# A change to a kernel

A Trainium2 kernel in Tile for eight cores. Each change is traced through the code before it is run; then its result is given, and at the end why.

## The kernel

This version passes the check below.

~~~python
from contextlib import ExitStack
import ml_dtypes
import numpy as np
import concourse.bass as bass
from concourse import mybir
F32 = mybir.dt.float32
BF = mybir.dt.bfloat16
I32 = mybir.dt.int32
ACT = mybir.ActivationFunctionType
ALU = mybir.AluOpType
AX = mybir.AxisListType
PSUM = bass.MemoryType.PSUM
ET = mybir.EngineType
EPS = 1e-5
RANKS = ("core_a", "core_b", "hbm")
SCALE = float(1.0 / np.sqrt(8.0))
SAFE = 40.0
def input_shard_spec():
    rows = (RANKS, None)
    spec = {"L0_attn_x": (RANKS, None, None)}
    for k in ("attn_wq", "attn_wk", "attn_wv", "attn_wo", "attn_w1", "attn_w2", "attn_w3", "ffn_h1_w", "ffn_h2_w", "ffn_w3_w"):
        spec["L0_" + k] = rows
    for k in ("ffn_h1_s", "ffn_h2_s", "ffn_w3_s"):
        spec["L0_" + k] = (RANKS,)
    return spec
def _const_table():
    p = np.arange(128)
    dk = p % 8
    pos = np.arange(512, dtype=np.float64)
    ang = pos[None, :] / np.power(10000.0, 2.0 * (dk // 2) / 8.0)[:, None]
    cos = np.cos(ang)
    sin = np.sin(ang) * np.where(dk % 2 == 0, -1.0, 1.0)[:, None]
    jm = ((p // 8) % 4)[:, None] == np.repeat(np.arange(4), 256)[None, :]
    return np.concatenate([cos, sin, jm], axis=1).astype(np.float32).astype(ml_dtypes.bfloat16)
def kernel(tc, ins, outs):
    nc = tc.nc
    I = {k[3:]: v[tuple(slice(None) for _ in v.shape)] for k, v in ins.items()}
    out = outs[0][:, :, :]
    ctab_d = nc.inline_tensor(_const_table(), name="ctab")
    with tc.tile_pool(name="sb", bufs=1) as sb, tc.tile_pool(name="wk", bufs=3) as wk, tc.tile_pool(
        name="pp", bufs=14
    ) as pp, ExitStack() as stack:
        P = {}
        def psum_phase(i, m):
            stack.close()
            P["m"] = m
            P["ps"] = stack.enter_context(tc.tile_pool(name=f"ps{i}", bufs=2, space=PSUM, reuse_waits="tile"))
        def s_tile(name):
            return P["ps"].tile([128, 2, 512], F32, name=name, tag="s", bufs=2)
        def m_tile(shape, name, dt=F32):
            return P["ps"].tile(shape, dt, name=name, tag="m", bufs=P["m"])
        psum_phase(1, 3)
        xb = sb.tile([128, 4, 128], BF, name="xb")
        def load_x(g, eng):
            eng.dma_start(out=xb[:, 2 * g : 2 * g + 2, :], in_=I["attn_x"][0, 256 * g : 256 * g + 256].rearrange("(t p) d -> p t d", p=128))
        def load_rows(name, key, eng):
            t = sb.tile([128, 4, I[key].shape[1]], BF, name=name)
            eng.dma_start(out=t[:], in_=I[key].rearrange("(p c) d -> p c d", c=4))
            return t
        def load_vec(name, key, c, eng):
            t = sb.tile([I[key].shape[0] // c, c], BF, name=name)
            eng.dma_start(out=t[:], in_=I[key].rearrange("(p c) -> p c", c=c))
            return t
        dum = sb.tile([128, 512], BF, name="dum")
        nc.vector.memset(dum[:], 0.0)
        ident = sb.tile([128, 128], BF, name="ident")
        nc.vector.memset(ident[:], 1.0)
        nc.gpsimd.affine_select(out=ident[:], in_=ident[:], compare_op=ALU.is_equal, fill=0.0, base=0, pattern=[[1, 128]], channel_multiplier=-1)
        neghalf = sb.tile([128, 8], F32, name="neghalf")
        nc.vector.memset(neghalf[:], -0.5)
        vaug = sb.tile([128, 4, 16, 9], BF, name="vaug")
        def load_plain(name, key, eng):
            t = sb.tile(list(I[key].shape), BF, name=name)
            eng.dma_start(out=t[:], in_=I[key])
            return t
        load_x(0, nc.sync)
        fw1 = load_rows("fw1", "ffn_w1_w", nc.scalar)
        s1b = load_vec("s1b", "ffn_w1_s", 4, nc.gpsimd)
        fw2 = load_rows("fw2", "ffn_w2_w", nc.scalar)
        fh1 = load_plain("fh1", "ffn_h1_w", nc.sync)
        t1b = load_vec("t1b", "ffn_h1_s", 1, nc.gpsimd)
        s2b = load_vec("s2b", "ffn_w2_s", 4, nc.gpsimd)
        load_x(1, nc.sync)
        fh2 = load_plain("fh2", "ffn_h2_w", nc.sync)
        t2b = load_vec("t2b", "ffn_h2_s", 1, nc.gpsimd)
        gw1 = load_plain("gw1", "attn_w1", nc.sync)
        gw3 = load_plain("gw3", "attn_w3", nc.sync)
        fw3 = load_plain("fw3", "ffn_w3_w", nc.sync)
        gw2 = load_plain("gw2", "attn_w2", nc.sync)
        aw = sb.tile([16, 4, 128], BF, name="aw")
        for i, k in enumerate(("wq", "wk", "wv", "wo")):
            nc.sync.dma_start(out=aw[:, i, :], in_=I["attn_" + k])
        ctab = sb.tile([128, 2048], BF, name="ctab_sb")
        nc.sync.dma_start(out=ctab[:], in_=ctab_d[:, :])
        cosT = ctab[:, 0:512]
        sinT = ctab[:, 512:1024]
        jmask = ctab[:, 1024:2048].rearrange("p (j q) -> p j q", j=4)
        tiny = sb.tile([128, 2], F32, name="tiny")
        nc.vector.memset(tiny[:], 0.0)
        def preload(fn):
            return nc.scalar.activation(tiny[:, 1:2], tiny[:, 0:1], fn)
        w1T = sb.tile([128, 4, 128], BF, name="w1T")
        w2T = sb.tile([128, 4, 128], BF, name="w2T")
        GW = ((64, 4), (64, 6), (16, 14))
        my = [sb.tile([128, m, n], BF, name=f"my{i}") for i, (m, n) in enumerate(GW)]
        ev = [sb.tile([128, 8, m * n], BF, name=f"ev{i}") for i, (m, n) in enumerate(GW)]
        full = [e[:].rearrange("p r (o c) -> p (r o) c", c=n) for e, (m, n) in zip(ev, GW)]
        def h1T(k, c):
            return full[0][:, 128 * c : 128 * c + 128, k]
        def h2T(k, c):
            return full[1][:, 128 * c : 128 * c + 128, k]
        def g1T(c):
            return full[1][:, 128 * c : 128 * c + 128, 4]
        def g3T(c):
            return full[1][:, 128 * c : 128 * c + 128, 5]
        def w3T(k):
            return full[2][:, :, k]
        def g2T(k):
            return full[2][:, :, 4 + k]
        woT = full[2][:, :, 8]
        awT = [full[2][:, :, 9 + i] for i in range(5)]
        def fw1T(c):
            return w1T[:, c, :]
        def fw2T(c):
            return w2T[:, c, :]
        def dcopy(o, i):
            nc.vector.tensor_copy(o, i)
        def acopy(o, i):
            nc.scalar.copy(o, i)
        def transposes(blocks, name):
            pt = m_tile([128, len(blocks), 128], name, BF)
            for i, b in enumerate(blocks):
                nc.tensor.transpose(pt[:, i, :], in_=b, identity=ident[:])
            return pt
        def stats(src, name):
            T = len(src)
            st = wk.tile([128, T, 6], F32, name="st" + name, tag="st")
            mv = wk.tile([128, T, 2], F32, name="mv" + name, tag="mv")
            for i, s in enumerate(src):
                nc.vector.bn_stats(st[:, i, :], s)
                nc.vector.bn_aggr(mv[:, i, :], st[:, i, :])
            return mv
        def rsqrt(src_ap, n, name):
            r = wk.tile([128, n], F32, name="r" + name, tag="rs")
            nc.gpsimd.tensor_tensor(r[:], src_ap, neghalf[:, 0:n], op=ALU.pow)
            return r
        def to_T(xn, n, dst, evac):
            pt = transposes([xn[:, i, :] for i in range(n)], "ptT")
            evac(dst, pt[:].rearrange("p a b -> p (a b)"))
        def layernorm_T(src, n, name, dst, evac):
            mv = stats(src, name)
            ve = wk.tile([128, n], F32, name="ve" + name, tag="ve")
            nc.vector.tensor_scalar(ve[:], mv[:, :, 1], EPS, None, op0=ALU.add)
            r = rsqrt(ve[:], n, name)
            xn = wk.tile([128, n, 128], BF, name="xn" + name, tag="xn")
            for i in range(n):
                nc.vector.tensor_scalar(xn[:, i, :], src[i], mv[:, i, 0:1], r[:, i : i + 1], op0=ALU.subtract, op1=ALU.mult)
            to_T(xn, n, dst, evac)
        def gate_mm(wa, wb, xT, W, c0, cols, tag, name):
            nch = cols // W
            p = s_tile("pg" + name) if cols == 512 else m_tile([128, 2, cols], "pg" + name)
            for a, w in enumerate((wa, wb)):
                for c in range(nch):
                    nc.tensor.matmul(p[:, a, c * W : c * W + W], lhsT=w(c0 + c), rhs=xT, start=True, stop=True)
            return p
        def flat(ap):
            return ap.rearrange("p c w -> p (c w)")
        def gate_silu(p, dst, W, c0, cols, name):
            sl = wk.tile([128, cols], BF, name="sl" + name, tag="sl")
            nc.scalar.activation(sl[:], p[:, 0, :], ACT.Silu)
            nc.vector.tensor_tensor(flat(dst[:, c0 : c0 + cols // W, :]), p[:, 1, :], sl[:], op=ALU.mult)
        def gate_tanh(p, dst, W, c0, cols, name):
            th = wk.tile([128, cols], F32, name="th" + name, tag="th")
            nc.scalar.activation(th[:], p[:, 0, :], ACT.Tanh, scale=0.5)
            u = wk.tile([128, cols], F32, name="u" + name, tag="u")
            nc.vector.scalar_tensor_tensor(u[:], th[:], 1.0, p[:, 0, :], op0=ALU.add, op1=ALU.mult)
            nc.vector.scalar_tensor_tensor(flat(dst[:, c0 : c0 + cols // W, :]), u[:], 0.5, p[:, 1, :], op0=ALU.mult, op1=ALU.mult)
        def hid_mm(wT, src, W, c0, name):
            p = m_tile([128, 512], "ph" + name)
            for c in range(512 // W):
                for k in range(4):
                    nc.tensor.matmul(p[:, c * W : c * W + W], lhsT=wT(k, c0 + c), rhs=src[:, k, :], start=(k == 0), stop=(k == 3))
            return p
        def hid_act(p, dst, W, c0):
            nc.scalar.activation(flat(dst[:, c0 : c0 + 512 // W, :]), p[:], ACT.Gelu)
        def down(a, wT, n, name):
            p = m_tile([128, n, 128], "pd" + name)
            for t in range(n):
                for k in range(4):
                    nc.tensor.matmul(p[:, t, :], lhsT=a[:, k, t * 128 : t * 128 + 128], rhs=wT(k), start=(k == 0), stop=(k == 3))
            return p
        def ln_stats(src, n, name):
            mv = stats(src, name)
            ve = wk.tile([128, n], F32, name="ve" + name, tag="ve")
            nc.vector.tensor_scalar(ve[:], mv[:, :, 1], EPS, None, op0=ALU.add)
            return mv, rsqrt(ve[:], n, name)
        def ln_apply(src, n, mv, r, name):
            xn = wk.tile([128, n, 128], BF, name="xn" + name, tag="xn")
            for i in range(n):
                nc.vector.tensor_scalar(xn[:, i, :], src[i], mv[:, i, 0:1], r[:, i : i + 1], op0=ALU.subtract, op1=ALU.mult)
            return xn
        x1 = [sb.tile([128, 2, 128], F32, name=f"x1_{g}") for g in range(2)]
        xT = [sb.tile([128, 256], BF, name=f"xT{g}") for g in range(2)]
        h0 = [sb.tile([128, 4, 256], BF, name=f"h0{g}") for g in range(2)]
        a1 = [sb.tile([128, 4, 256], BF, name=f"a1{g}") for g in range(2)]
        a2 = [sb.tile([128, 4, 256], BF, name=f"a2{g}") for g in range(2)]
        zz = [sb.tile([128, 2, 128], F32, name=f"zz{g}") for g in range(2)]
        hT = [sb.tile([128, 256], BF, name=f"hT{g}") for g in range(2)]
        qm = sb.tile([128, 4, 512], BF, name="qm")
        qk = [sb.tile([128, 2, 256], BF, name=f"qk{g}") for g in range(2)]
        mx = sb.tile([128, 2, 2], F32, name="mx")
        cn = sb.tile([128, 4, 16, 8], BF, name="cn")
        cxt, prs, sc, dmp = {}, {}, {}, {}
        def filler(n=1):
            for _ in range(n):
                nc.tensor.matmul(dmp["t"][:], lhsT=dum[:, 0:128], rhs=dum[:], start=True, stop=True)
        class Unit:
            pass
        def unit(tl):
            U = Unit()
            U.n, U.g, U.i0 = len(tl), tl[0] // 2, tl[0] % 2
            U.lo, U.W, U.tl = 128 * U.i0, 128 * U.n, tl
            U.x = [x1[U.g][:, U.i0 + i, :] for i in range(U.n)]
            U.name = f"u{tl[0]}"
            return U
        units = [unit((0,)), unit((1,)), unit((2, 3))]
        def ai_stats(U):
            U.mv = stats(U.x, "b" + U.name)
            U.ve = sb.tile([128, 2, U.n], F32, name="ve2" + U.name)
            nc.vector.tensor_scalar(U.ve[:, 0, :], U.mv[:, :, 1], 1.0 + EPS, EPS * EPS, op0=ALU.mult, op1=ALU.add)
        def ai_pow(U):
            U.r = rsqrt(U.ve[:, 0, :], U.n, "b" + U.name)
        def ai_z(U):
            nc.vector.tensor_scalar(U.ve[:, 1, :], U.mv[:, :, 1], EPS, None, op0=ALU.add)
            rz = rsqrt(U.ve[:, 1, :], U.n, "bz" + U.name)
            yield
            for i in range(U.n):
                nc.vector.tensor_scalar(zz[U.g][:, U.i0 + i, :], U.x[i], U.mv[:, i, 0:1], rz[:, i : i + 1], op0=ALU.subtract, op1=ALU.mult)
            yield
        def ai_T(U):
            hn = ln_apply(U.x, U.n, U.mv, U.r, "hn" + U.name)
            to_T(hn, U.n, hT[U.g][:, U.lo : U.lo + U.W], dcopy)
        def ai_qkv(U):
            h = hT[U.g][:, U.lo : U.lo + U.W]
            U.pa = m_tile([128, 2, U.W], "pqk")
            U.pb = m_tile([128, 2, U.W], "pqks")
            for p, o in ((U.pa, 0), (U.pb, 3)):
                for i in range(2):
                    nc.tensor.matmul(p[:, i, :], lhsT=awT[o + i], rhs=h, start=True, stop=True)
        def ai_v(U, ev_):
            pv = m_tile([128, U.n, 16, 8], "pv")
            for t in range(U.n):
                nc.tensor.matmul(pv[:, t, :, :], lhsT=hT[U.g][:, U.lo + t * 128 : U.lo + t * 128 + 128], rhs=awT[2], start=True, stop=True)
            ev_(vaug[:, U.tl[0] : U.tl[0] + U.n, :, 0:8], pv[:])
        def ai_rope(U):
            w = U.W
            t1 = wk.tile([128, 2, w], BF, name="t1", tag="t1")
            t2 = wk.tile([128, 2, w], BF, name="t2", tag="t2")
            sl = slice(U.tl[0] * 128, U.tl[0] * 128 + w)
            ls = slice(U.lo, U.lo + w)
            nc.vector.tensor_tensor(t1[:], U.pa[:], cosT[:, sl].unsqueeze(1).to_broadcast([128, 2, w]), op=ALU.mult)
            nc.vector.tensor_tensor(t2[:], U.pb[:], sinT[:, sl].unsqueeze(1).to_broadcast([128, 2, w]), op=ALU.mult)
            nc.vector.tensor_tensor(qk[U.g][:, :, ls], t1[:], t2[:], op=ALU.add)
            nc.vector.tensor_tensor(qm[:, :, sl], qk[U.g][:, 0, ls].unsqueeze(1).to_broadcast([128, 4, w]), jmask[:, :, 0:w], op=ALU.mult)
        def ai_max(g):
            nc.vector.tensor_reduce(mx[:, g, :], qk[g][:], axis=AX.X, op=ALU.max, apply_absolute_value=True)
        def scores(qb, gp, kb):
            s = s_tile("sc")
            for gi in range(2):
                r0 = 32 * (2 * gp + gi)
                nc.tensor.matmul(
                    s[:, gi, :],
                    lhsT=qk[kb // 2][r0 : r0 + 32, 1, (kb % 2) * 128 : (kb % 2) * 128 + 128],
                    rhs=qm[r0 : r0 + 32, :, qb * 128 : qb * 128 + 128],
                    start=True,
                    stop=True,
                    tile_position=(r0, 0),
                )
            return s
        def expo(qb, gp, kb, s):
            pr = pp.tile([128, 2, 512], BF, name="pr", tag="pr")
            nc.scalar.activation(pr[:], s[:], ACT.Exp, scale=SCALE)
            if kb == qb:
                v = pr[:].rearrange("p g (n w) -> p (g n) w", w=128)
                nc.gpsimd.affine_select(out=v, in_=v, compare_op=ALU.is_ge, fill=0.0, base=0, pattern=[[0, 8], [1, 128]], channel_multiplier=-1)
            prs[(qb, gp, kb)] = pr
        def av(qb, gp):
            if gp == 0:
                cxt[qb] = P["ps"].tile([128, 16, 9], F32, name="cx", tag="cx", bufs=1)
            for gi in range(2):
                for j in range(4):
                    h = 4 * (2 * gp + gi) + j
                    for kb in range(qb + 1):
                        nc.tensor.matmul(cxt[qb][:, h, :], lhsT=prs[(qb, gp, kb)][:, gi, j * 128 : j * 128 + 128], rhs=vaug[:, kb, h, :], start=(kb == 0), stop=(kb == qb))
        def normalise(qb):
            cx = cxt[qb]
            rc = wk.tile([128, 16, 1], F32, name="rc", tag="rc")
            nc.vector.reciprocal(rc[:], cx[:, :, 8:9])
            nc.vector.tensor_tensor(cn[:, qb], cx[:, :, 0:8], rc[:].to_broadcast([128, 16, 8]), op=ALU.mult)
        class Grp:
            pass
        grp = []
        for gi, tl in enumerate([(0, 1), (2,), (3,)]):
            G = Grp()
            G.tl, G.n, G.W, G.name = tl, len(tl), 128 * len(tl), f"g{gi}"
            for nm, shape, dt in (
                ("y", [128, G.n, 128], F32),
                ("zx", [128, G.n, 128], F32),
                ("x2", [128, G.n, 128], F32),
                ("yT", [128, G.W], BF),
                ("f", [128, 4, G.W], BF),
                ("xT", [128, G.W], BF),
                ("h0", [128, 4, G.W], BF),
                ("a1", [128, 4, G.W], BF),
                ("a2", [128, 4, G.W], BF),
                ("x3", [128, G.n, 128], BF),
                ("every", [128, 8, G.W], BF),
            ):
                setattr(G, nm, sb.tile(shape, dt, name=nm + G.name))
            G.xh = x1[tl[0] // 2][:, tl[0] % 2 : tl[0] % 2 + G.n, :]
            G.zh = zz[tl[0] // 2][:, tl[0] % 2 : tl[0] % 2 + G.n, :]
            grp.append(G)
        def gated(G, wa, wb, xT, dst, cols, name):
            prev = None
            for c0 in range(0, 4, cols // G.W):
                p = gate_mm(wa, wb, xT, G.W, c0, cols, "m", name)
                if prev is not None:
                    gate_tanh(prev[0], dst, G.W, prev[1], cols, name)
                prev = (p, c0)
                yield
            gate_tanh(prev[0], dst, G.W, prev[1], cols, name)
            yield
        def post1(G, cols, evac):
            n, tl = G.n, G.tl
            pt = transposes([cn[:, t].rearrange("p h d -> p (h d)") for t in tl], "ptc")
            cT = wk.tile([128, n, 128], BF, name="cT", tag="cT")
            evac(cT[:], pt[:])
            yield
            po = m_tile([128, n, 128], "po")
            for i in range(n):
                nc.tensor.matmul(po[:, i, :], lhsT=cT[:, i, :], rhs=woT, start=True, stop=True)
            nc.vector.tensor_tensor(G.y[:], po[:], G.zh, op=ALU.add)
            mv = stats([G.y[:, i, :] for i in range(n)], "c" + G.name)
            ms = wk.tile([128, n], F32, name="ms", tag="ms")
            nc.vector.tensor_tensor(ms[:], mv[:, :, 0], mv[:, :, 0], op=ALU.mult)
            nc.vector.scalar_tensor_tensor(ms[:], mv[:, :, 1], EPS, ms[:], op0=ALU.add, op1=ALU.add)
            r = rsqrt(ms[:], n, "c" + G.name)
            nc.gpsimd.tensor_tensor(G.zx[:], G.xh, G.y[:], op=ALU.add)
            yield
            hn = wk.tile([128, n, 128], BF, name="hm", tag="xn")
            for i in range(n):
                nc.vector.tensor_scalar(hn[:, i, :], G.y[:, i, :], r[:, i : i + 1], None, op0=ALU.mult)
            yield
            to_T(hn, n, G.yT[:], evac)
            yield
            yield from gated(G, g1T, g3T, G.yT[:], G.f, cols, "s" + G.name)
            pd = down(G.f, g2T, n, "e" + G.name)
            nc.vector.tensor_tensor(G.x2[:], pd[:], G.zx[:], op=ALU.add)
            x2 = [G.x2[:, i, :] for i in range(n)]
            mv, r = ln_stats(x2, n, "d" + G.name)
            yield
            xn = ln_apply(x2, n, mv, r, "d" + G.name)
            yield
            to_T(xn, n, G.xT[:], evac)
            yield
            yield from gated(G, fw1T, fw2T, G.xT[:], G.h0, cols, "h" + G.name)
        def post2(G):
            nch = 512 // G.W
            for wT, src, dst, nm in ((h1T, G.h0, G.a1, "i"), (h2T, G.a1, G.a2, "j")):
                for c0 in range(0, 4, nch):
                    p = hid_mm(wT, src, G.W, c0, nm + G.name)
                    hid_act(p, dst, G.W, c0)
                    yield
            pd = down(G.a2, w3T, G.n, "k" + G.name)
            nc.vector.tensor_tensor(G.x3[:], pd[:], G.x2[:], op=ALU.add)
            yield
        stack2 = ExitStack()
        stack2.enter_context(tc.manual_schedule(engines={ET.PE, ET.Activation, ET.DVE, ET.Pool}))
        preload(ACT.Silu)
        dmp["t"] = P["ps"].tile([128, 512], F32, name="dmt", tag="dm", bufs=1)
        filler(9)
        xs = [[xb[:, 2 * g + i, :] for i in range(2)] for g in range(2)]
        wsc = [sb.tile([128, 4, 128], BF, name=f"ws{i}") for i in range(2)]
        fh1s = sb.tile([64, 512], BF, name="fh1s")
        fh2s = sb.tile([64, 512], BF, name="fh2s")
        fw3s = sb.tile([16, 512], BF, name="fw3s")
        s2f = sb.tile([128, 4], F32, name="s2f")
        def small_T(pt, o, blk):
            n = blk.shape[0]
            nc.tensor.transpose(pt[:, o : o + n], in_=blk, identity=ident[0:n, 0:n])
        with tc.collective(replica_groups=[list(range(8))], shared_outs=[e[:] for e in ev], sems=3) as cc:
            def send(i):
                cc.remote_dma_broadcast_einops(ev[i][:], my[i][:].rearrange("p o c -> p (o c)"), remote_sem=cc.sems[i], repeat="R p f -> S p R f")
                cc.wait_inc(cc.sems[i], 16, acquire=[ev[i][:]])
            mv0, r0 = ln_stats(xs[0], 2, "a0")
            n2b = load_vec("n2b", "attn_norm2_w", 1, nc.gpsimd)
            s3b = load_vec("s3b", "ffn_w3_s", 1, nc.gpsimd)
            n1b = load_vec("n1b", "attn_norm1_w", 1, nc.gpsimd)
            nc.vector.tensor_scalar(fh1s[:], fh1[:], t1b[:], None, op0=ALU.mult)
            nc.vector.tensor_tensor(wsc[0][:], fw1[:], s1b[:].unsqueeze(2).to_broadcast([128, 4, 128]), op=ALU.mult)
            nc.scalar.copy(s2f[:], s2b[:])
            for c in range(3):
                nc.scalar.mul(wsc[1][:, c, :], fw2[:, c, :], s2f[:, c : c + 1])
            nc.vector.tensor_scalar(wsc[1][:, 3, :], fw2[:, 3, :], s2f[:, 3:4], None, op0=ALU.mult)
            pth = m_tile([128, 256], "pth1", BF)
            for k in range(4):
                small_T(pth, 64 * k, fh1s[:].rearrange("p (i k) -> p k i", k=4)[:, k, :])
            pt1 = transposes([wsc[0][:, c, :] for c in range(4)], "ptw")
            dcopy(my[0][:].rearrange("p o c -> p c o"), pth[:].rearrange("p (c o) -> p c o", c=4))
            send(0)
            acopy(w1T[:], pt1[:])
            filler(1)
            pt2 = transposes([wsc[1][:, c, :] for c in range(4)], "ptw")
            xn0 = ln_apply(xs[0], 2, mv0, r0, "a0")
            dcopy(w2T[:], pt2[:])
            to_T(xn0, 2, xT[0][:], acopy)
            nc.vector.tensor_scalar(fh2s[:], fh2[:], t2b[:], None, op0=ALU.mult)
            mv1, r1 = ln_stats(xs[1], 2, "a1")
            pth = m_tile([128, 384], "pth2", BF)
            for k in range(4):
                small_T(pth, 64 * k, fh2s[:, 128 * k : 128 * k + 128])
            small_T(pth, 256, gw1[:])
            small_T(pth, 320, gw3[:])
            m1 = my[1][:].rearrange("p o c -> p c o")
            pv_ = pth[:].rearrange("p (c o) -> p c o", c=6)
            dcopy(m1[:, 0:4], pv_[:, 0:4])
            nc.vector.tensor_scalar(m1[:, 4:6], pv_[:, 4:6], n2b[:], None, op0=ALU.mult)
            send(1)
            nc.gpsimd.memset(vaug[:], 1.0)
            pA = [gate_mm(fw1T, fw2T, xT[0][:], 256, c, 512, "s", "a") for c in (0, 2)]
            xn1 = ln_apply(xs[1], 2, mv1, r1, "a1")
            gate_silu(pA[0], h0[0], 256, 0, 512, "a")
            to_T(xn1, 2, xT[1][:], dcopy)
            gate_silu(pA[1], h0[0], 256, 2, 512, "a")
            pB = [gate_mm(fw1T, fw2T, xT[1][:], 256, c, 512, "s", "b") for c in (0, 2)]
            nc.vector.tensor_scalar(fw3s[:], fw3[:], s3b[:], 0.5, op0=ALU.mult, op1=ALU.mult)
            p3 = m_tile([128, 192], "pth3", BF)
            for k in range(4):
                small_T(p3, 16 * k, fw3s[:, 128 * k : 128 * k + 128])
                small_T(p3, 64 + 16 * k, gw2[:, 128 * k : 128 * k + 128])
            for i, j in enumerate((3, 0, 1, 2)):
                small_T(p3, 128 + 16 * i, aw[:, j, :])
            m2 = my[2][:].rearrange("p o c -> p c o")
            pv_ = p3[:].rearrange("p (c o) -> p c o", c=12)
            dcopy(m2[:, 0:9], pv_[:, 0:9])
            nc.vector.tensor_scalar(m2[:, 9:12], pv_[:, 9:12], n1b[:], None, op0=ALU.mult)
            for t in range(2):
                nc.vector.tensor_scalar(
                    m2[:, 12:14].rearrange("p c (m t) -> p c m t", t=2)[:, :, :, t],
                    pv_[:, 9:11].rearrange("p c (m t) -> p c m t", t=2)[:, :, :, 1 - t],
                    n1b[:],
                    None,
                    op0=ALU.mult,
                )
            send(2)
            gate_silu(pB[0], h0[1], 256, 0, 512, "b")
            gate_silu(pB[1], h0[1], 256, 2, 512, "b")
            preload(ACT.Gelu)
            for g in range(2):
                for c in (0, 2):
                    p = hid_mm(h1T, h0[g], 256, c, f"b{g}")
                    hid_act(p, a1[g], 256, c)
        for c in (0, 2):
            p = hid_mm(h2T, a1[0], 256, c, "c0")
            hid_act(p, a2[0], 256, c)
        p = hid_mm(h2T, a1[1], 256, 0, "c1")
        hid_act(p, a2[1], 256, 0)
        pd = down(a2[0], w3T, 2, "d0")
        for i in range(2):
            nc.vector.tensor_tensor(x1[0][:, i, :], pd[:, i, :], xb[:, i, :], op=ALU.add)
            ai_stats(units[i])
            ai_pow(units[i])
        p = hid_mm(h2T, a1[1], 256, 2, "c1")
        hid_act(p, a2[1], 256, 2)
        preload(ACT.Exp)
        filler(2)
        hn = [ln_apply(U.x, U.n, U.mv, U.r, "hn" + U.name) for U in units[:2]]
        to_T(hn[0], 1, hT[0][:, 0:128], dcopy)
        pdB = down(a2[1], w3T, 2, "d1")
        to_T(hn[1], 1, hT[0][:, 128:256], dcopy)
        ai_qkv(units[0])
        filler(1)
        ai_rope(units[0])
        ai_qkv(units[1])
        filler(4)
        sc[0] = scores(0, 0, 0)
        sc[1] = scores(0, 1, 0)
        ai_v(units[0], acopy)
        ai_v(units[1], acopy)
        ai_rope(units[1])
        nc.vector.tensor_tensor(x1[1][:], pdB[:], xb[:, 2:4, :], op=ALU.add)
        ai_stats(units[2])
        filler(2)
        psum_phase(2, 2)
        dmp["t"] = P["ps"].tile([128, 512], F32, name="dmt", tag="dm", bufs=1)
        work = [(qb, gp, kb) for qb in range(4) for gp in range(2) for kb in [qb, *range(qb)]]
        def side_b():
            U = units[2]
            ai_pow(U)
            yield
            ai_T(U)
            yield
            ai_qkv(U)
            yield
            ai_rope(U)
            yield
            ai_v(U, dcopy)
            yield
            for U in units:
                yield from ai_z(U)
            ai_max(0)
            yield
            ai_max(1)
            yield
        bg = [side_b()]
        def step_bg():
            for g in list(bg):
                try:
                    next(g)
                except StopIteration:
                    bg.remove(g)
        pend = []
        LAG = 2
        def flush_av():
            q_, g_, _ = pend.pop(0)
            av(q_, g_)
            if g_ == 1:
                normalise(q_)
                for G in grp[:-1]:
                    if G.tl[-1] == q_:
                        bg.append(post1(G, 256, dcopy))
        for i, (qb, gp, kb) in enumerate(work):
            expo(qb, gp, kb, sc.pop(i))
            if i >= 1:
                step_bg()
            if pend and i - pend[0][2] >= LAG:
                flush_av()
            filler(1)
            if i + 2 < len(work):
                sc[i + 2] = scores(*work[i + 2])
            if i + 1 == len(work) or work[i + 1][:2] != (qb, gp):
                pend.append((qb, gp, i))
        while pend[:-1]:
            flush_av()
        av(*pend[0][:2])
        normalise(3)
        psum_phase(3, 4)
        p3 = post1(grp[2], 512, acopy)
        first = True
        while bg:
            step_bg()
            next(p3)
        preload(ACT.Gelu)
        rest = post2(grp[0]), post2(grp[1])
        live = [p3, *rest]
        def chain(*gs):
            for g in gs:
                yield from g
        others = chain(*rest)
        alive = True
        for _ in p3:
            next(others, None)
        for _ in others:
            pass
        for _ in post2(grp[2]):
            pass
        stack2.close()
        with tc.collective(replica_groups=[list(range(8))], shared_outs=[G.every[:] for G in grp], sems=3) as cc:
            for G, sem in zip(grp, cc.sems):
                cc.remote_dma_broadcast_einops(G.every[:], G.x3[:].rearrange("p t d -> p (t d)"), remote_sem=sem, repeat="R p f -> S p R f")
            for G, sem in zip(grp, cc.sems):
                cc.wait_inc(sem, 16, acquire=[G.every[:]])
        for G, eng in zip(grp, (nc.sync, nc.sync, nc.sync)):
            for i, t in enumerate(G.tl):
                eng.dma_start(
                    out=out[:, 128 * t : 128 * t + 128, :].rearrange("b p d -> p b d"),
                    in_=G.every[:, :, i * 128 : i * 128 + 128],
                )
~~~

## The check

Each version is built for the chip and then run in the instruction-level simulator with its race detector on. The run must end, and the outputs must be finite and agree with the reference within bounds. A version can fail by a data race, a semaphore race, a deadlock, NaN or inf, wrong values, a read of memory that it has not written, or a refusal by the build. The simulator fills memory that was never written with NaN and refuses most reads of bytes that still belong to an earlier tile. Tile gives a tile its slot at its first write; tiles of one tag take their slots in the order in which the code first writes them, while other ready work may be reordered; a deadlock over slots is found when the kernel is built. The race detector takes semaphore waits and drains, with what follows from them, as order. Queue order serves between TensorE's matmuls and transposes, except in the row-tile case below; on another engine it does not order a compute instruction's write after an earlier compute instruction's read, whatever the distance. It also counts as data races, when nothing orders them, two engines on one PSUM bank and 32-partition quadrant, reads included; two matmuls from different row tiles of one tiling mode into one bank and quadrant; and two Pool instructions in which different Q7 cores both read or both write the same 16 partitions, the cores being counted from each operand's start partition. A wait on an engine's compute instruction covers its earlier compute instructions. Most reads of SBUF or PSUM bytes last written under another tensor's name are refused, padding included.

## Change 1, to the kernel above

~~~diff
--- before.py
+++ after.py
@@ -75,14 +75,13 @@
             return t
         load_x(0, nc.sync)
         fw1 = load_rows("fw1", "ffn_w1_w", nc.scalar)
-        s1b = load_vec("s1b", "ffn_w1_s", 4, nc.gpsimd)
+        fh1 = load_plain("fh1", "ffn_h1_w", nc.gpsimd)
+        s1b = load_vec("s1b", "ffn_w1_s", 4, nc.sync)
         fw2 = load_rows("fw2", "ffn_w2_w", nc.scalar)
-        fh1 = load_plain("fh1", "ffn_h1_w", nc.sync)
+        s2b = load_vec("s2b", "ffn_w2_s", 4, nc.sync)
         t1b = load_vec("t1b", "ffn_h1_s", 1, nc.gpsimd)
-        s2b = load_vec("s2b", "ffn_w2_s", 4, nc.gpsimd)
         load_x(1, nc.sync)
         fh2 = load_plain("fh2", "ffn_h2_w", nc.sync)
-        t2b = load_vec("t2b", "ffn_h2_s", 1, nc.gpsimd)
         gw1 = load_plain("gw1", "attn_w1", nc.sync)
         gw3 = load_plain("gw3", "attn_w3", nc.sync)
         fw3 = load_plain("fw3", "ffn_w3_w", nc.sync)
@@ -176,13 +175,13 @@
             nc.vector.scalar_tensor_tensor(u[:], th[:], 1.0, p[:, 0, :], op0=ALU.add, op1=ALU.mult)
             nc.vector.scalar_tensor_tensor(flat(dst[:, c0 : c0 + cols // W, :]), u[:], 0.5, p[:, 1, :], op0=ALU.mult, op1=ALU.mult)
         def hid_mm(wT, src, W, c0, name):
-            p = m_tile([128, 512], "ph" + name)
+            p = s_tile("ph" + name)[:, 0, :] if P.get("tail") else m_tile([128, 512], "ph" + name)[:]
             for c in range(512 // W):
                 for k in range(4):
                     nc.tensor.matmul(p[:, c * W : c * W + W], lhsT=wT(k, c0 + c), rhs=src[:, k, :], start=(k == 0), stop=(k == 3))
             return p
         def hid_act(p, dst, W, c0):
-            nc.scalar.activation(flat(dst[:, c0 : c0 + 512 // W, :]), p[:], ACT.Gelu)
+            nc.scalar.activation(flat(dst[:, c0 : c0 + 512 // W, :]), p, ACT.Gelu)
         def down(a, wT, n, name):
             p = m_tile([128, n, 128], "pd" + name)
             for t in range(n):
@@ -393,46 +392,55 @@
                 cc.remote_dma_broadcast_einops(ev[i][:], my[i][:].rearrange("p o c -> p (o c)"), remote_sem=cc.sems[i], repeat="R p f -> S p R f")
                 cc.wait_inc(cc.sems[i], 16, acquire=[ev[i][:]])
             mv0, r0 = ln_stats(xs[0], 2, "a0")
+            t2b = load_vec("t2b", "ffn_h2_s", 1, nc.gpsimd)
             n2b = load_vec("n2b", "attn_norm2_w", 1, nc.gpsimd)
             s3b = load_vec("s3b", "ffn_w3_s", 1, nc.gpsimd)
             n1b = load_vec("n1b", "attn_norm1_w", 1, nc.gpsimd)
-            nc.vector.tensor_scalar(fh1s[:], fh1[:], t1b[:], None, op0=ALU.mult)
             nc.vector.tensor_tensor(wsc[0][:], fw1[:], s1b[:].unsqueeze(2).to_broadcast([128, 4, 128]), op=ALU.mult)
             nc.scalar.copy(s2f[:], s2b[:])
             for c in range(3):
                 nc.scalar.mul(wsc[1][:, c, :], fw2[:, c, :], s2f[:, c : c + 1])
+            nc.vector.tensor_scalar(fh1s[:], fh1[:], t1b[:], None, op0=ALU.mult)
+            pt1 = transposes([wsc[0][:, c, :] for c in range(4)], "ptw")
+            acopy(w1T[:], pt1[:])
             nc.vector.tensor_scalar(wsc[1][:, 3, :], fw2[:, 3, :], s2f[:, 3:4], None, op0=ALU.mult)
             pth = m_tile([128, 256], "pth1", BF)
             for k in range(4):
                 small_T(pth, 64 * k, fh1s[:].rearrange("p (i k) -> p k i", k=4)[:, k, :])
-            pt1 = transposes([wsc[0][:, c, :] for c in range(4)], "ptw")
+            pt2 = transposes([wsc[1][:, c, :] for c in range(4)], "ptw")
+            xn0 = ln_apply(xs[0], 2, mv0, r0, "a0")
             dcopy(my[0][:].rearrange("p o c -> p c o"), pth[:].rearrange("p (c o) -> p c o", c=4))
             send(0)
-            acopy(w1T[:], pt1[:])
-            filler(1)
-            pt2 = transposes([wsc[1][:, c, :] for c in range(4)], "ptw")
-            xn0 = ln_apply(xs[0], 2, mv0, r0, "a0")
             dcopy(w2T[:], pt2[:])
             to_T(xn0, 2, xT[0][:], acopy)
             nc.vector.tensor_scalar(fh2s[:], fh2[:], t2b[:], None, op0=ALU.mult)
             mv1, r1 = ln_stats(xs[1], 2, "a1")
+            pA = [gate_mm(fw1T, fw2T, xT[0][:], 256, 0, 512, "s", "a")]
             pth = m_tile([128, 384], "pth2", BF)
             for k in range(4):
                 small_T(pth, 64 * k, fh2s[:, 128 * k : 128 * k + 128])
             small_T(pth, 256, gw1[:])
             small_T(pth, 320, gw3[:])
+            pA.append(gate_mm(fw1T, fw2T, xT[0][:], 256, 2, 512, "s", "a"))
+            gate_silu(pA[0], h0[0], 256, 0, 512, "a")
+            n2f = sb.tile([128, 1], F32, name="n2f")
+            nc.scalar.copy(n2f[:], n2b[:])
             m1 = my[1][:].rearrange("p o c -> p c o")
             pv_ = pth[:].rearrange("p (c o) -> p c o", c=6)
-            dcopy(m1[:, 0:4], pv_[:, 0:4])
-            nc.vector.tensor_scalar(m1[:, 4:6], pv_[:, 4:6], n2b[:], None, op0=ALU.mult)
+            acopy(m1[:, 0:4], pv_[:, 0:4])
+            nc.scalar.mul(m1[:, 4:6], pv_[:, 4:6], n2f[:])
             send(1)
             nc.gpsimd.memset(vaug[:], 1.0)
-            pA = [gate_mm(fw1T, fw2T, xT[0][:], 256, c, 512, "s", "a") for c in (0, 2)]
             xn1 = ln_apply(xs[1], 2, mv1, r1, "a1")
-            gate_silu(pA[0], h0[0], 256, 0, 512, "a")
-            to_T(xn1, 2, xT[1][:], dcopy)
             gate_silu(pA[1], h0[0], 256, 2, 512, "a")
+            to_T(xn1, 2, xT[1][:], acopy)
             pB = [gate_mm(fw1T, fw2T, xT[1][:], 256, c, 512, "s", "b") for c in (0, 2)]
+            gate_silu(pB[0], h0[1], 256, 0, 512, "b")
+            gate_silu(pB[1], h0[1], 256, 2, 512, "b")
+            preload(ACT.Gelu)
+            for c in (0, 2):
+                p = hid_mm(h1T, h0[0], 256, c, "b0")
+                hid_act(p, a1[0], 256, c)
             nc.vector.tensor_scalar(fw3s[:], fw3[:], s3b[:], 0.5, op0=ALU.mult, op1=ALU.mult)
             p3 = m_tile([128, 192], "pth3", BF)
             for k in range(4):
@@ -453,13 +461,9 @@
                     op0=ALU.mult,
                 )
             send(2)
-            gate_silu(pB[0], h0[1], 256, 0, 512, "b")
-            gate_silu(pB[1], h0[1], 256, 2, 512, "b")
-            preload(ACT.Gelu)
-            for g in range(2):
-                for c in (0, 2):
-                    p = hid_mm(h1T, h0[g], 256, c, f"b{g}")
-                    hid_act(p, a1[g], 256, c)
+            for c in (0, 2):
+                p = hid_mm(h1T, h0[1], 256, c, "b1")
+                hid_act(p, a1[1], 256, c)
         for c in (0, 2):
             p = hid_mm(h2T, a1[0], 256, c, "c0")
             hid_act(p, a2[0], 256, c)
@@ -482,21 +486,22 @@
         filler(1)
         ai_rope(units[0])
         ai_qkv(units[1])
-        filler(4)
+        filler(2)
         sc[0] = scores(0, 0, 0)
         sc[1] = scores(0, 1, 0)
-        ai_v(units[0], acopy)
-        ai_v(units[1], acopy)
-        ai_rope(units[1])
         nc.vector.tensor_tensor(x1[1][:], pdB[:], xb[:, 2:4, :], op=ALU.add)
         ai_stats(units[2])
+        ai_pow(units[2])
+        ai_rope(units[1])
         filler(2)
+        for U in units[:2]:
+            ai_v(U, dcopy)
         psum_phase(2, 2)
         dmp["t"] = P["ps"].tile([128, 512], F32, name="dmt", tag="dm", bufs=1)
         work = [(qb, gp, kb) for qb in range(4) for gp in range(2) for kb in [qb, *range(qb)]]
         def side_b():
             U = units[2]
-            ai_pow(U)
+            yield
             yield
             ai_T(U)
             yield
@@ -520,7 +525,7 @@
                 except StopIteration:
                     bg.remove(g)
         pend = []
-        LAG = 2
+        LAG = 3
         def flush_av():
             q_, g_, _ = pend.pop(0)
             av(q_, g_)
@@ -535,7 +540,7 @@
                 step_bg()
             if pend and i - pend[0][2] >= LAG:
                 flush_av()
-            filler(1)
+            filler(2 if i < 6 else 1)
             if i + 2 < len(work):
                 sc[i + 2] = scores(*work[i + 2])
             if i + 1 == len(work) or work[i + 1][:2] != (qb, gp):
@@ -544,22 +549,19 @@
             flush_av()
         av(*pend[0][:2])
         normalise(3)
-        psum_phase(3, 4)
-        p3 = post1(grp[2], 512, acopy)
-        first = True
-        while bg:
-            step_bg()
-            next(p3)
+        P["tail"] = True
         preload(ACT.Gelu)
-        rest = post2(grp[0]), post2(grp[1])
-        live = [p3, *rest]
         def chain(*gs):
             for g in gs:
                 yield from g
-        others = chain(*rest)
-        alive = True
-        for _ in p3:
-            next(others, None)
+        others = chain(post2(grp[0]), post2(grp[1]))
+        for _ in post1(grp[2], 512, acopy):
+            if bg:
+                step_bg()
+            else:
+                next(others, None)
+        while bg:
+            step_bg()
         for _ in others:
             pass
         for _ in post2(grp[2]):
~~~

### Trace

1. Hunks, in order.
 - Loads: `fh1` moves to the gpsimd queue, `s1b` and `s2b` move to sync, and `t2b` leaves the load block.
 - `hid_mm`/`hid_act`: the tile is `s_tile(...)[:, 0, :]` when `P.get("tail")` is set, else an m tile; an AP is returned and `p` is read without `[:]`.
 - First collective: `t2b` is loaded there; transposes, `send(0)`, gate matmuls and evacuations are reordered. New tile `n2f`; part of `my[1]` is written by ScalarE. `hid_mm` for `h0[0]` moves ahead of `send(2)`.
 - Before phase 2: fillers drop from 4 to 2, `ai_pow(units[2])` moves up, and the `ai_v` calls move to the end with `dcopy`.
 - `side_b`: `ai_pow(U)` becomes a bare `yield`.
 - Loop: `LAG` goes from 2 to 3, and there are more fillers.
 - Tail: `psum_phase(3, 4)` is removed, `P["tail"]` is set, and the generators are driven in a new order.

2. Moved loads. `t2b` is now created after `mv0, r0 = ln_stats(...)` and first read by `nc.vector.tensor_scalar(fh2s[:], fh2[:], t2b[:], ...)`, which still comes later. `s1b`, `s2b` and `fh1` keep their destination tiles and are written before `wsc[0]`, `s2f` and `fh1s` read them. Both queue kinds carry plain copies with no cast. Tile puts the waits on these reads, so the queue change moves only timing.

3. First collective, m tag (3 slots). The order of first writes is pt1, pth1, pt2, ptT, pth2, and so on. pt1 is read by `acopy(w1T...)`, pth1 by `dcopy(my[0]...)`, pt2 by `dcopy(w2T...)`. ptT, the fourth, needs one freed slot. The reader of pt1 depends only on pt1, so PE waits on an ACT instruction that does not wait on PE's later work. No cycle forms there.

4. s tag in that part (2 slots). pA[0] and pA[1] fill both slots. `gate_silu(pA[0])` and `gate_silu(pA[1])` both precede the `pB` matmuls, so both slots have readers issued before reuse.

5. ScalarE on `my[1]`. `n2f` is written by `nc.scalar.copy(n2f[:], n2b[:])` before `nc.scalar.mul(m1[:, 4:6], ..., n2f[:])`. ScalarE may read bf16 from PSUM, and its output here is in SBUF. `send(1)` follows both writes. `hid_mm(h1T, h0[0])` reads `full[0]`, whose `wait_inc` came with `send(0)`, above it. The operands are legal and the reads have writers.

6. PSUM space in the tail. Phase 2 has s 2×2 banks, m 2, dm 1 and cx 1, which is 8 banks. Keeping that pool needs nothing new. `s_tile(...)[:, 0, :]` is 512 fp32 values, one bank.

7. `LAG` = 3. The `work` list has 2 + 4 + 6 + 8 = 20 entries. Groups end at i = 0, 1, 3, 5, 8, 11, 15, 19, and flushes fall at i = 3, 4, 6, 8, 11, 14, 18, leaving (3,1,19) for the code after the loop. The cx slot is used for one qb at a time. Live `pr` tiles stay below 14. `post1(grp[0])` is appended at i = 8 and first steps at i = 9. Its second step, at i = 10, reads `G.zh`, so the position of `side_b` matters and has to be counted.

8. `side_b` counted by hand. `step_bg()` runs when `i >= 1`, once per trip, so resume number k falls at i = k. The version before had resume 1 `ai_pow`, 2 `ai_T`, 3 `ai_qkv`, 4 `ai_rope`, 5 `ai_v`. The new generator begins `U = units[2]`, `yield`, `yield`, `ai_T(U)`. Resume 1 stops at the first yield and resume 2 at the second. Resume 3 is `ai_T`, 4 is `ai_qkv`, 5 is `ai_rope`, 6 is `ai_v`. Everything is one trip later.
 - For step 7: zz of unit 0 is written at resume 8 and of unit 1 at resume 10. At i = 10 `side_b` stands first in `bg`, so `post1` reads zz after it is written.

9. Question: does any consumer of unit 2's rope need it at i = 4? The score prefetch is `sc[i + 2] = scores(*work[i + 2])`, after `step_bg()` in the same trip.
 - i = 0: `work[2]` = (1,0,1), on `qk[0]`. Both of its halves were written by `ai_rope(units[0])` and `ai_rope(units[1])` before the loop.
 - i = 3: `work[5]` = (1,1,0), still `qk[0]`.
 - i = 4: `work[6]` = (2,0,2), because indices 0–1 are qb 0, 2–5 are qb 1 and 6 starts qb 2 with `kb = qb`. `scores(2, 0, 2)` takes `lhsT=qk[kb // 2][...]`, which is `qk[1][r0:r0+32, 1, 0:128]`, and `rhs=qm[..., 256:384]`.

10. The writers of `qk[1]` and of `qm[:, :, 256:512]`. Only `ai_rope(U)` writes them, through `qk[U.g]` and `qm[:, :, sl]` with U = `units[2]` (g = 1, `sl` 256:512). No memset covers either. `ai_rope(units[2])` is called only inside `side_b`, at resume 5, hence i = 5. At i = 4 the generator has just done `ai_qkv(U)`, and the score matmuls are then issued with no writer before them.
 - In the earlier version resume 4 was the rope and fell at i = 4, just ahead of the prefetch. There was no trip to spare.

11. Could Tile repair this by waiting for the later write? Its dependencies come from accesses already recorded when an instruction is traced. A write traced later is ordered after the earlier read, not before it. PE is also under `tc.manual_schedule`, so its instructions are not moved past one another to help. `qk[1]` has no earlier write and so no slot at the time of the read. The read is of bytes never written, whether it is caught while the program is made or when the simulator reaches it. For `qm` the columns 256:384 are likewise unwritten.

12. Remaining place: the tail. post1 of grp 2 with cols 512 takes s tiles and holds one across a yield, while one `hid_mm` at most uses the other slot. `others` starts only once `bg` is empty, so `G.h0` of groups 0 and 1 is written first. m has 2 slots with held gate tiles, but their readers depend only on matmuls already issued. No fault was found here.

13. Weighing. The premature score read at i = 4 is certain on every schedule, since the program text itself puts it before the only write. Any NaN it would carry into `expo` comes after the read. The version is expected to fail by reading `qk[1]` and `qm` columns that nothing has written.

Verdict before the run: it reads memory that it has not written, or goes out of bounds (chance of passing: 3 in 100).

### Result

The version read memory that it had not written, or went out of bounds.

~~~text
concourse.bass_interp.WorkerFailure: Worker process crashed during simulation: 1 (exit code 1), 2 (exit code 1), 3 (exit code 1), 4 (exit code 1), 5 (exit code 1), 6 (exit code 1), 7 (exit code 1), 8 (exit code 1)
Worker 1 raised RuntimeError: Attempt to read data for sbuf tensor qk1_172 (id: 49) accessed memory that's uninitialized
(The other workers' errors are in this exception's `raised`, and on stderr.)
~~~

## Trying a fix

Steps 8 to 10 found it: the tensor in the message, `qk1_172`, is `qk[1]`. `scores(2, 0, 2)` reads it at i = 4, while `ai_rope(units[2])` comes at resume 5, because `side_b` carries two bare `yield` lines where only the moved `ai_pow` left a gap.

~~~diff
--- before.py
+++ after.py
@@ -503,5 +503,4 @@
             U = units[2]
             yield
-            yield
             ai_T(U)
             yield
~~~

Resume 2 is again `ai_T`, resume 4 `ai_rope`, ahead of the prefetch at i = 4; `zz` of units 0 and 1 is written by i = 9, before `post1` reads it at i = 10. The hidden risk is the tail, with two m slots: counted by steps, no transposed or down tile is asked for while `grp[0]` and `grp[1]` both hold a gate tile, so a deadlock looks unlikely. Chance of passing: 90 in 100.

The patched version passed the check.

The run confirms that, with one `yield` fewer, every read finds written bytes; the patched version was not run on a chip. The patch cures the fault by restoring the order of write and read; it writes no wait itself, since Tile makes the read wait for a write traced before it. It gives up only the extra trip before `ai_T(U)`; `ai_pow(units[2])` stays ahead of the loop. The pass agrees with the forecast's slot count for the tail, but no run tested that hunk alone.

## Why change 1 failed

The deciding rule is the check's refusal of a read of unwritten memory. The order comes from the program text: a write traced later cannot be the source of an earlier read. Before the change only the count of resumes protected these lines, since the rope ran inside `step_bg()` just ahead of the prefetch in the same trip. A chip would be harmed: the matmul would take stale SBUF bytes as keys and queries for block (2, 0, 2), and nothing recomputes those scores.

The trace in hindsight. Steps 8 to 10 decided it and recount correctly.

Step 11 says `qk[1]` had "no slot at the time of the read" and leaves open where the read is caught. The message comes from the simulation, so the build had finished and given the tensor a place. The simulator caught the read, not the build.

Step 1's "part of `my[1]`" understates the change: `acopy(m1[:, 0:4], ...)` and `nc.scalar.mul(m1[:, 4:6], ...)` put all six of its columns on ScalarE, which has no bearing on the fault. Step 2's "no cast" rests on input dtypes that are not printed.

Step 12's reason is too short: a reader of a held gate tile also sits in the ScalarE or VectorE queue behind every evacuation traced before it on that engine, such as the `acopy` calls of `post1(grp[2], 512, acopy)`. What matters is that no such evacuated tile is requested while both m slots are held. Its finding of no fault in the tail agrees with the pass of the patched version, which keeps that tail.

To carry over. When a generator stepped once per loop trip gains or loses a `yield`, recount the trip of each of its writes against every read of the same bytes outside it, here the prefetch `scores(*work[i + 2])`, because program order decides which read sees the write.
